# A change to a kernel

A Trainium2 kernel in raw Bass. Each change is traced through the code before it is run; then its result is given, and at the end why.

## The inputs

The reference program's inputs, by name, type and shape:

~~~text
x: float32 [8, 56, 128]
ctx_512: float32 [8, 1500, 64]
L0_attn_Wq: float32 [128, 128]
L0_attn_bq: float32 [128]
L0_attn_Wk: float32 [128, 128]
L0_attn_bk: float32 [128]
L0_attn_Wv: float32 [128, 128]
L0_attn_bv: float32 [128]
L0_attn_Wo: float32 [128, 128]
L0_attn_bo: float32 [128]
L0_xattn_ln1_g: float32 [128]
L0_xattn_ln1_b: float32 [128]
L0_xattn_ln2_g: float32 [128]
L0_xattn_ln2_b: float32 [128]
L0_xattn_a1_wq: float32 [16, 128, 32]
L0_xattn_a1_wk: float32 [16, 128, 32]
L0_xattn_a1_wv: float32 [16, 128, 32]
L0_xattn_a1_li1_w: float32 [512, 128]
L0_xattn_a1_li1_b: float32 [128]
L0_xattn_a1_lnx_g: float32 [128]
L0_xattn_a1_lnx_b: float32 [128]
L0_xattn_a1_lny_g: float32 [128]
L0_xattn_a1_lny_b: float32 [128]
L0_xattn_a1_ln3_g: float32 [128]
L0_xattn_a1_ln3_b: float32 [128]
L0_xattn_a1_li2_w: float32 [128, 512]
L0_xattn_a1_li2_b: float32 [512]
L0_xattn_a1_li3_w: float32 [512, 128]
L0_xattn_a1_li3_b: float32 [128]
L0_xattn_a2_wq: float32 [16, 128, 32]
L0_xattn_a2_wk: float32 [16, 64, 32]
L0_xattn_a2_wv: float32 [16, 64, 32]
L0_xattn_a2_li1_w: float32 [512, 128]
L0_xattn_a2_li1_b: float32 [128]
L0_xattn_a2_lnx_g: float32 [128]
L0_xattn_a2_lnx_b: float32 [128]
L0_xattn_a2_lny_g: float32 [64]
L0_xattn_a2_lny_b: float32 [64]
L0_xattn_a2_ln3_g: float32 [128]
L0_xattn_a2_ln3_b: float32 [128]
L0_xattn_a2_li2_w: float32 [128, 512]
L0_xattn_a2_li2_b: float32 [512]
L0_xattn_a2_li3_w: float32 [512, 128]
L0_xattn_a2_li3_b: float32 [128]
L0_ffn_weight: float32 [128, 128]
L0_ffn_bias: float32 [128]
L1_attn_conv_w: float32 [128, 4]
L1_attn_gate_w: float32 [128, 128]
L1_attn_gate_b: float32 [128]
L1_attn_mlp_up_w: float32 [512, 128]
L1_attn_mlp_up_b: float32 [512]
L1_attn_mlp_down_w: float32 [128, 512]
L1_attn_mlp_down_b: float32 [128]
L1_attn_state_in_w: float32 [512, 128]
L1_attn_state_out_w: float32 [128, 512]
L1_attn_state_decay_logit: float32 [4]
L1_attn_read_bits_w: float32 [18, 128]
L1_attn_write_bits_w: float32 [18, 128]
L1_attn_qkey_w: float32 [32, 128]
L1_attn_wkey_w: float32 [32, 128]
L1_attn_value_w: float32 [32, 128]
L1_attn_mem_out_w: float32 [128, 32]
L1_attn_write_gate_w: float32 [1, 128]
L1_attn_write_gate_b: float32 [1]
L1_attn_gate_long_w: float32 [1, 128]
L1_attn_gate_long_b: float32 [1]
L1_attn_gate_mem_w: float32 [1, 128]
L1_attn_gate_mem_b: float32 [1]
L1_xattn_Wq: float32 [128, 128]
L1_xattn_bq: float32 [128]
L1_xattn_Wk: float32 [64, 128]
L1_xattn_bk: float32 [128]
L1_xattn_Wv: float32 [64, 128]
L1_xattn_bv: float32 [128]
L1_xattn_Wo: float32 [128, 128]
L1_xattn_bo: float32 [128]
L1_ffn_gate_weight: float32 [8, 128]
L1_ffn_w_gate: float32 [8, 64, 128]
L1_ffn_w_up: float32 [8, 64, 128]
L1_ffn_w_down: float32 [8, 128, 64]
L1_ffn_ws_gate: float32 [128, 128]
L1_ffn_ws_up: float32 [128, 128]
L1_ffn_ws_down: float32 [128, 128]
~~~

## The kernel

This version passes the check below. Parts that the changes do not touch are left out, as marked.

~~~python
import itertools
from contextlib import ExitStack
import concourse.bass as bass
from concourse import mybir
F32 = mybir.dt.float32
BF16 = mybir.dt.bfloat16
I32 = mybir.dt.int32
ALU = mybir.AluOpType
ACT = mybir.ActivationFunctionType
X_AXIS = mybir.AxisListType.X
XY_AXES = mybir.AxisListType.XY
BATCH, SEQ, DM, CTX, CD = 8, 56, 128, 1500, 64
N = BATCH * SEQ
NP = N + 8
HEADS, TILES = 16, 4
PAIRS = BATCH // 2
CHUNKS, CP = 12, 125
ROWT = HEADS * SEQ // 128
TBLK, TB = 3, 500
# ... lines 20 to 27 stand in the diff
WARM_D, WARM_F, WARM_G, WARM_H = 6, 72, 4, 1
MAGIC = 1.5 * 2.0 ** 23 / 8
class Signal:
    def __init__(self, sem, products):
        self.sem, self.products, self.made = sem, products, 0
# ... lines 33 to 36 left out
    def count(self, product):
        return self.products.index(product) + 1
def build(nc, packs, where, ctx512, out):
    with ExitStack() as ctx:
        def sb(name, shape, dt=F32):
            return ctx.enter_context(nc.sbuf_tensor(name, shape, dt))
        def sem(name):
# ... lines 44 to 50 stand in the diff
            return params[p][0:rows, at + lo:at + (n if hi is None else hi)]
        def col(name, j=0, rows=128):
            return par(name, j, j + 1, rows)
        psum = ctx.enter_context(nc.psum_tensor("psum", [128, 8, 512], F32))
        def bank(b, n=512, rows=128):
            return psum[0:rows, b, 0:n]
# ... lines 57 to 66 stand in the diff
        crstd = sb("crstd", [CP, 96])
        csq = params["first"][0:CP, N:N + 24 * CD].rearrange("p (a b) -> p a b", b=CD)
        xT = par("x")
        t1 = sb("t1", [128, NP])
# ... lines 71 to 84 left out
        qmem = qT[:, :, :].rearrange("p a b -> p (a b)")
        def spare(lo, shape, rows=128):
# ... lines 87 to 93 stand in the diff
                self.at = 0
            def take(self, shape, dt=F32, rows=128):
                n = 1
                for s in shape:
                    n *= s
                words = n if dt != BF16 else (n + 1) // 2
                v = scratch[0:rows, self.at:self.at + words]
                self.at += words
                assert self.at <= SCRATCH, self.at
                if dt != F32:
                    v = v.bitcast(dt)
                if len(shape) == 2:
                    v = v.rearrange("p (a b) -> p a b", b=shape[1])
                if len(shape) == 3:
                    v = v.rearrange("p (a b c) -> p a b c", b=shape[1], c=shape[2])
                return v
        R = Region()
# ... lines 111 to 116 left out
        sm16 = R.take([16])
        rc16 = R.take([16])
# ... lines 119 to 128 stand in the diff
            CR["qb", i] = R.take([896], BF16)
        CR["p"] = R.take([RING, 896])
# ... lines 131 to 133 left out
        nmx = R.take([8], BF16)
        un = kT[:, 0, 0:ROWT * CD].rearrange("p (r d) -> p r d", d=CD)
# ... lines 136 to 149 stand in the diff
        tok_ones = sem("token_ones")
# ... lines 151 to 162 stand in the diff
        cx_sum, cx_cen, cx_sq, cx_var, cx_log, cx_rstd = (
            sem("ctx_" + n) for n in ("sum", "cen", "sq", "var", "log", "rstd"))
# ... lines 165 to 172 left out
        LEAD = (slice(0, 2 * SEQ), slice(2 * SEQ, N))
# ... lines 174 to 259 left out
        a1_act = sig("self_act", [f"q{j}" for j in range(4)] + [f"v{p}" for p in pairs]
# ... lines 261 to 405 left out
        def self_pe(pe):
# ... lines 407 to 427 left out
            def scores(p):
# ... lines 429 to 444 left out
            def turned(p):
# ... lines 446 to 454 left out
            def outputs(p):
# ... lines 456 to 611 left out
        class Mlp:
# ... lines 613 to 619 left out
            def proj_pe(self, pe, w, p, groups, ready, value):
                pe.wait_ge(ready, value)
                at = parts_of(self.k)[p]
# ... lines 623 to 688 left out
                nc.vector.tensor_tensor(t1[:, 0:N], xo[:, 0:N], x[:, 0:N], ALU.add).then_inc(*self.dve.done("sum"))
# ... lines 690 to 692 left out
                dve.wait_ge(self.dve.sem, self.dve.count("sum"))
# ... lines 694 to 698 left out
        class FirstMlp:
# ... lines 700 to 703 left out
            def project_pe(self, pe, g):
                pe.wait_ge(a1_act.sem, a1_act.count(f"o{g}"))
                at = psum[:, 7, 256:368] if g == 0 else psum[:, 3, 112 * (g - 1):112 * g]
# ... lines 707 to 750 left out
            def outer_dve(self, dve, p):
                dve.wait_ge(self.pe.sem, self.pe.count(f"proj{p}"))
                at = psum[:, 7, 256:368] if p == 0 else bank(3, width(LEAD[1]))
                nc.vector.scalar_tensor_tensor(xo[:, LEAD[p]], at, col("a1_li1_b"), xa[:, LEAD[p]], ALU.add,
                                               ALU.add).then_inc(*self.dve.done(f"xo{p}"))
            def sum_dve(self, dve, p):
                dve.wait_ge(self.dve.sem, self.dve.count(f"xo{p}"))
                nc.vector.tensor_tensor(t1[:, LEAD[p]], xo[:, LEAD[p]], xa[:, LEAD[p]], ALU.add
                                        ).then_inc(*self.dve.done(f"sum{p}"))
            def residual_dve(self, dve, p):
                dve.wait_ge(self.pe.sem, self.pe.count(f"down{p}"))
# ... lines 762 to 782 stand in the diff
            return at
        def slot_of(h):
            return 8 * (h % 4 // 2) + 2 * (h // 4) + h % 2
        class Cross:
# ... lines 787 to 805 stand in the diff
                            for u in lot:
                                owner = b - 1 if u[0] in "NO" else b + 1
                                self.steps[-1][-1][-1].append((u, len(self.order), owner))
                                self.order.append((u, owner))
                self.last = [(u, len(self.order) + k, BATCH - 1)
# ... lines 811 to 830 stand in the diff
            def index(self, kind, k, b):
                return self.order.index(((kind, k), b))
            def pe_unit(self, pe, u, idx, b):
                kind, k = u
                if kind == "M" and b == 0 and (self.biased or k < 14):
# ... lines 836 to 853 stand in the diff
                            rows = slice(64 * half, 64 * half + 64)
                            h = 4 * j + r
                            mm = nc.tensor.matmul(psum[0:65, self.home(idx + half), 56 * n:56 * n + 56],
                                                  par(self.wk, 65 * h, 65 * h + 65)[rows, :],
                                                  qT[rows, j, 56 * b:56 * b + 56], start=True, stop=True)
# ... lines 859 to 881 stand in the diff
                    for r in range(4 * k, min(4 * k + 4, ROWT)):
                        mm = nc.tensor.matmul(psum[:, B, 128 * (r % 4):128 * (r % 4) + 128],
                                              nmx[:, r:r + 1].to_broadcast([128, 128]), ident16[:, :],
                                              start=True, stop=True)
                elif kind == "N":
                    if k == 0:
                        pe.wait_ge(self.mean_set, b + 1)
# ... lines 889 to 891 left out
                else:
                    pe.wait_ge(self.mean_turned, 2 * b + 2)
# ... lines 894 to 899 left out
                mm.then_inc(self.aux_ready, 1)
            def wait_low(self, pe, n):
                on_pool = low_on_pool(n)
                count = sum(low_on_pool(m) == on_pool for m in range(n + 1))
# ... lines 904 to 919 stand in the diff
                else:
# ... lines 921 to 940 stand in the diff
                pe.wait_ge(start.sem, start.count("qb3"))
                for n in range(CHUNKS * BATCH):
                    b, c, i = n // CHUNKS, n % CHUNKS, n // CHUNKS % 2
                    lots = list(self.steps[b][c])
# ... lines 945 to 955 left out
                    if n >= 2:
                        pe.wait_ge(self.probs, n - 1)
                    S = 2 + 2 * (n % 2)
# ... lines 959 to 972 stand in the diff
                    if c or not b:
# ... lines 974 to 979 left out
                if projection is not None:
                    done = self.index("O", 0, BATCH - 2)
                    pe.wait_ge(self.probs, CHUNKS * BATCH)
                    projection(0, [HALVES[0]], self.aux_freed, self.freed(done))
                    projection(1, [slice(N // 2, N - SEQ)], self.aux_freed, self.freed(done))
                if projection is None:
                    pe.wait_ge(self.probs, CHUNKS * BATCH)
# ... lines 987 to 995 left out
            def act_unit(self, act, u, idx, b):
                kind, k = u
                B, i = self.home(idx), b % 2
                if kind == "Q":
                    act.wait_ge(self.aux_ready, idx + 1)
                    if k == 0 and b >= 2:
                        act.wait_ge(self.aux_freed, self.freed(self.index("A", 1, b - 2)))
                    cols = slice(HALF * k, HALF * k + HALF)
                    if self.biased:
                        nc.scalar.activation(CR["qb", i][96:97, cols], psum[64:65, B, 0:HALF], ACT.Copy)
# ... lines 1006 to 1038 stand in the diff
                    units = list(itertools.chain(*self.steps[b][c]))
                    if c == 0 and b:
# ... lines 1041 to 1043 left out
                    act.wait_ge(self.scores, n + 1)
                    if n >= RING:
                        act.wait_ge(self.pv_done, n - RING + 1)
# ... lines 1047 to 1056 stand in the diff
                        context_square(act, 3)
                    if self is cross1 and n == 9:
# ... lines 1059 to 1061 left out
            def low_part(self, eng, ops, n, done):
                eng.wait_ge(self.probs, n + 1)
                if n >= RING:
                    eng.wait_ge(self.pv_done, n - RING + 1)
                ops.tensor_tensor(CR["pl"][0:CP, n % RING, :], CR["p"][0:CP, n % RING, :], p_high(n % RING),
                                  ALU.subtract).then_inc(done, 1)
            def dve_unit(self, dve, u, idx, b):
                kind, k = u
                B, i = self.home(idx), b % 2
                if kind == "Q":
                    dve.wait_ge(self.q_high, 2 * (b - 1) + k + 1)
                    cols = slice(HALF * k, HALF * k + HALF)
                    nc.vector.tensor_tensor(CR["qb", i][0:64, cols], bank(B, HALF, 64), CR["qa", i][0:64, cols],
                                            ALU.subtract).then_inc(self.aux_freed, 1)
                elif kind == "M":
                    dve.wait_ge(self.aux_ready, idx + 1)
                    r, t = k // TBLK, k % TBLK
                    nc.vector.tensor_reduce(mxp[:, r, t:t + 1], bank(B, TB), X_AXIS, ALU.max).then_inc(self.aux_freed, 1)
                    if k == 20:
                        dve.wait_ge(self.aux_freed, self.freed(idx))
                        nc.vector.tensor_reduce(nmx[:, 0:ROWT], mxp[:, :, :], X_AXIS, ALU.max,
                                                negate=True).then_inc(self.max_set, 1)
                elif kind == "A":
                    dve.wait_ge(self.aux_ready, idx + 1)
                    lo, hi = (0, 512) if k == 0 else (512, 896)
# ... lines 1087 to 1101 stand in the diff
                        dve.wait_ge(self.aux_ready, self.index("O", 0, b - 1) + 1)
                    lo, hi = (0, 512) if k == 0 else (512, 896)
# ... lines 1104 to 1108 left out
                    ins.then_inc(self.mean_turned, 1)
                elif kind == "O":
                    dve.wait_ge(self.aux_ready, idx + 1)
                    nc.vector.tensor_copy(oT[:, :, 56 * b:56 * b + 56],
                                          psum[:, B, 0:224].rearrange("p (j t) -> p j t", t=56)
                                          ).then_inc(self.aux_freed, 1)
            def mean(self, dve, b):
                sums = psum[:, 6, 0:65 * ROWT].rearrange("p (r d) -> p r d", d=65)
                dve.wait_ge(self.pv_done, CHUNKS * (b + 1))
                nc.vector.reciprocal(rec[:, 0:ROWT], sums[:, :, 64]).then_inc(self.rec_set, 1)
                dve.wait_ge(self.rec_set, b + 1)
# ... lines 1120 to 1138 stand in the diff
                nc.vector.tensor_copy(CR["qa", 0][64:128, 0:2 * HALF], CR["qa", 0][0:64, 0:2 * HALF]
                                      ).then_inc(self.front_dve, 1)
# ... lines 1141 to 1152 stand in the diff
                    units = list(itertools.chain(*self.steps[b][c]))
                    if c == LAG - 1 and b:
                        self.mean(dve, b - 1)
                    if c != 1:
                        for unit in units:
                            self.dve_unit(dve, *unit)
# ... lines 1159 to 1166 stand in the diff
                        context_var(dve, 2 if n == 2 else 3)
# ... lines 1168 to 1174 left out
            def split_tokens(self, pool, b, k):
                i, lot = b % TOKENS, slice(6 * k, 6 * k + 6)
                at = slice(CHUNKS * b + 6 * k, CHUNKS * b + 6 * k + 6)
                src = self.src[:, at, :]
                if self is cross1:
                    nc.gpsimd.tensor_tensor(src, src, bc(crstd[:, at], CD), ALU.mult).then_inc(tok_scaled, 1)
                    pool.wait_ge(tok_scaled, 2 * b + k + 1)
                nc.gpsimd.tensor_copy(tok[i][:, lot, 64:128], src).then_inc(self.tok_high, 1)
                pool.wait_ge(self.tok_high, 2 * b + k + 1)
                nc.gpsimd.tensor_tensor(tok[i][:, lot, 0:64], src, tok[i][:, lot, 64:128],
                                        ALU.subtract).then_inc(self.tok_set, 1)
            def run_pool(self, pool):
                for n in range(CHUNKS * BATCH):
# ... lines 1188 to 1205 stand in the diff
        ln_c = sig("norms_c_dve", ["x20", "x21", "x30", "x31", "r30", "r31", "yr", "x40", "x41", "x50", "x51", "x60", "x61"])
        q2, q3 = (sig(n + "_pe", ["qa0", "qa1"] + [f"qb{j}" for j in range(4)]) for n in ("q2", "q3"))
# ... lines 1208 to 1210 left out
        cross1 = Cross("cross1", nrm, "a2_wk", "a2_wv", False)
        cross2 = Cross("cross2", raw, "x_wk", "x_wv", True)
        REST = (3, 1, 7, 3)
        def lead_queries_pe(pe, w, x, ready, s):
            if w == "x_wq":
                pe.wait_ge(loaded["fifth"], 16 * PIECES)
            pe.wait_ge(*ready[0])
            for j in range(4):
                at = psum[:, 4, 112 * j:112 * j + 112] if w == "a2_wq" else psum[:, 2 + j // 2, 112 * (j % 2):112 * (j % 2) + 112]
                mm = nc.tensor.matmul(at, par(w, 128 * j, 128 * j + 128), x[:, LEAD[0]], start=True, stop=True)
                if j % 2:
                    mm.then_inc(*s.done(f"qa{j // 2}"))
# ... lines 1223 to 1321 left out
        R = Region()
        R.at = held
# ... lines 1324 to 1350 left out
        R = Region()
# ... lines 1352 to 1372 left out
        def mem_pe_run(pe):
# ... lines 1374 to 1385 left out
            for b, n in ((5, "a"), (6, "b"), (4, "c"), (3, "r")):
                rows = slice(64, 128) if n == "r" else slice(0, 64)
# ... lines 1388 to 1393 left out
            for b, l, r in ((3, fa, fb), (5, fc, fr)):
                for h in range(2):
                    for g in range(4):
                        rows, cols = slice(32 * h, 32 * h + 8), slice(112 * g, 112 * g + 112)
# ... lines 1398 to 1415 left out
            pe.wait_ge(m_dve.sem, m_dve.count("same"))
# ... lines 1417 to 1451 left out
            act.wait_ge(m_pe.sem, m_pe.count("tok"))
# ... lines 1453 to 1463 left out
            act.wait_ge(m_act.sem, m_act.count("tok"))
# ... lines 1465 to 1509 left out
        def mem_dve_run(dve):
# ... lines 1511 to 1536 left out
            dve.wait_ge(m_pe.sem, m_pe.count("same"))
            def wide(name):
                return par(name, rows=112).unsqueeze(1).to_broadcast([112, 2, 448])
            def flat(ap):
# ... lines 1541 to 1543 left out
            nc.vector.scalar_tensor_tensor(flat(er), two_banks(5), 5.0, wide("earlier"), ALU.is_gt, ALU.mult
                                           ).then_inc(*m_dve.done("er"))
            dve.wait_ge(m_dve.sem, m_dve.count("el"))
            nc.vector.tensor_reduce(cnt[0:112], el[0:112], X_AXIS, ALU.add).then_inc(*m_dve.done("count"))
            dve.wait_ge(m_dve.sem, m_dve.count("count"))
# ... lines 1549 to 1732 left out
        def _(sp):
            def in_pieces(p):
                n = packs[p].shape[1]
                for k in range(PIECES):
                    cols = slice(n * k // PIECES, n * (k + 1) // PIECES)
                    sp.dma_start(params[p][:, cols], packs[p][:, cols]).then_inc(loaded[p], 16)
            for p in ("first", "second"):
                sp.dma_start(params[p][:, :], packs[p]).then_inc(loaded[p], 16)
            for g in range(PAIRS):
                dst = raw[:, crows(g), :].rearrange("p (b c) d -> p b (c d)", b=2)
                src = ctx512[2 * g:2 * g + 2].rearrange("b (p c) d -> p b (c d)", c=CHUNKS)
                if g:
                    sp.wait_ge(a0_dve.sem, a0_dve.count(f"s{g-1}"))
                for rows in (slice(0, EVEN), slice(EVEN, CP)):
# ... lines 1747 to 1765 stand in the diff
            sp.wait_ge(stored, 32)
        @block.gpsimd
        def _(pool):
# ... lines 1769 to 1771 left out
            nc.gpsimd.memset(pr_[:, :, :], 0.0).then_inc(pads_set, 1)
# ... lines 1773 to 1781 stand in the diff
            nc.gpsimd.tensor_tensor(keys, keys, par("lnyg2").unsqueeze(1).to_broadcast([128, HEADS, CD]), ALU.mult
# ... lines 1783 to 1785 left out
            pool.wait_ge(a1_dve.sem, a1_dve.count(f"p{PAIRS-1}"))
# ... lines 1787 to 1789 left out
            pool.wait_ge(cross1.tok_set, 2)
            pool.wait_ge(a1_act.sem, a1_act.count(f"o{PAIRS-1}"))
# ... lines 1792 to 1799 left out
            pool.wait_ge(cross2.tok_set, 1)
# ... lines 1801 to 1815 left out
        def _(act):
# ... lines 1817 to 1821 left out
            act.wait_ge(loaded["third"], 16 * PIECES)
# ... lines 1823 to 1830 left out
            tables("gelu_and_others")
# ... lines 1832 to 1837 stand in the diff
            rstd_act(act, 4, 1)
            sq_act(act, 5, 1)
# ... lines 1840 to 1854 left out
            act.wait_ge(bq_scaled, 1)
# ... lines 1856 to 1861 stand in the diff
            ln_act(act, 12)
# ... lines 1863 to 1865 left out
        def _(dve):
# ... lines 1867 to 1871 left out
            dve.wait_ge(loaded["third"], 16 * PIECES)
            norm_dve(dve, 2, xn, ln_a, "xn", "a1_lnx_g", "a1_lnx_b")
            dve.wait_ge(ln_a.sem, ln_a.count("xn1"))
# ... lines 1875 to 1883 stand in the diff
            norm_part(dve, 5, 0, xn, ln_b, "xn", "a2_lnx_g", "a2_lnx_b")
            cross1.front_dve_run(dve, {
# ... lines 1886 to 1900 left out
            nc.vector.tensor_tensor(t1[:, 0:N], xo[:, 0:N], x2[:, 0:N], ALU.add).then_inc(*ln_c.done("yr"))
# ... lines 1902 to 1917 left out
            for p, cols in enumerate(HALVES):
                dve.wait_ge(x_pe.sem, p + 1)
                nc.vector.scalar_tensor_tensor(t1[:, cols], var(12, p), x_bias[:, :], x2[:, cols], ALU.add,
                                               ALU.add).then_inc(*x_dve.done(f"sum{p}"))
# ... lines 1922 to 1925 left out
        def _(pe):
            attn0_pe(pe)
# ... lines 1928 to 1934 stand in the diff
            cen_pe(pe, 4, 0, t1, both(mlp1.dve, "res"))
# ... lines 1936 to 2015 left out
    same = (a // 56) == (b // 56)
# ... lines 2017 to 2053 left out
def _packs(i):
# ... lines 2055 to 2058 left out
    def rows(v, n=128):
# ... lines 2060 to 2103 left out
    A = "L1_attn_"
# ... lines 2105 to 2117 left out
    for at, n in ((0, "write"), (64, "read")):
# ... lines 2119 to 2123 left out
    fifth = {}
# ... lines 2125 to 2135 left out
    fifth["e_gate"] = i[E + "w_gate"].reshape(512, 128).T
    fifth["e_up"] = i[E + "w_up"].reshape(512, 128).T
# ... lines 2138 to 2145 stand in the diff
            a = fit(a)
# ... lines 2147 to 2151 left out
def kernel(**inputs):
# ... lines 2153 to 2157 left out
    packed, where = _packs(inputs)
# ... lines 2159 to 2169 left out
~~~

## The check

Each version is built for the chip and then run in the instruction-level simulator with its race detector on. The run must end, and the outputs must be finite and agree with the reference within bounds. A version can fail by a data race, a semaphore race, a deadlock, NaN or inf, wrong values, a read of memory that it has not written, or a refusal by the build. The simulator fills memory that was never written with NaN and refuses most reads of bytes that still belong to an earlier tile.

## Change 1, to the kernel above

~~~diff
--- before.py
+++ after.py
@@ -20,8 +20,7 @@
 HALF = N
 FP6_MAX = 7.5
 RING = 4
-TOKENS = 4
-TURNED = 2
+TOKENS = 3
 PIECES = 4
 EVEN = CP // 16 * 16
 WARM, WARM2 = 2, 8
@@ -44,7 +43,7 @@
             return ctx.enter_context(nc.semaphore(name))
         def sig(name, products):
             return Signal(sem(name), products)
-        params = {p: sb("w_" + p, list(a.shape)) for p, a in packs.items() if p not in ("fifth", "turned")}
+        params = {p: sb("w_" + p, list(a.shape)) for p, a in packs.items() if p != "fifth"}
         params["fifth"] = params["third"][:, 0:packs["fifth"].shape[1]]
         def par(name, lo=0, hi=None, rows=128):
             p, at, n = where[name]
@@ -57,10 +56,11 @@
         raw = sb("raw", [CP, BATCH * CHUNKS, CD])
         normed = sb("nrm", [128, BATCH * CHUNKS, CD])
         nrm = normed[0:CP]
-        flat = normed[:, :, :].rearrange("p a b -> p (a b)")
-        turned = [flat[:, CTX * i:CTX * i + CTX] for i in range(TURNED)]
-        tokmem = sb("tok", [CP, TOKENS, CHUNKS * 129 // 2])
-        tok = [tokmem[:, i, :].bitcast(BF16).rearrange("p (c d) -> p c d", d=129) for i in range(TOKENS)]
+        tokmem = sb("tok", [128, TOKENS, CHUNKS * 64])
+        token_rows = [tokmem[:, i, :].bitcast(BF16) for i in range(TOKENS)]
+        tok = [t[0:CP].rearrange("p (c d) -> p c d", d=128) for t in token_rows]
+        highmem = sb("tok_high", [CP, TOKENS, CHUNKS * 65 // 2])
+        tok1 = [highmem[:, i, :].bitcast(BF16).rearrange("p (c d) -> p c d", d=65) for i in range(TOKENS)]
         ident16 = sb("ident16", [128, 128], BF16)
         csum = sb("csum", [CP, 96])
         cvar = sb("cvar", [CP, 96])
@@ -87,7 +87,7 @@
             n = shape[0] * (shape[1] if len(shape) > 1 else 1)
             v = qmem[0:rows, lo:lo + n]
             return v.rearrange("p (a b) -> p a b", b=shape[1]) if len(shape) > 1 else v
-        SCRATCH = 11600
+        SCRATCH = 11200
         scratch = sb("scratch", [128, SCRATCH])
         class Region:
             def __init__(self):
@@ -119,10 +119,8 @@
         R = Region()
         CR = {}
         for i in range(2):
-            CR["ya", i] = R.take([CTX], BF16)
-            CR["yb", i] = R.take([CTX], BF16)
-        for n, at in (("ya", CTX * TURNED), ("yb", CTX * TURNED + CTX // 2)):
-            CR[n, 2] = flat[:, at:at + CTX // 2].bitcast(BF16)
+            CR["ya", i] = R.take([CHUNKS * 128], BF16)
+            CR["yb", i] = R.take([CHUNKS * 128], BF16)
         held = R.at
         for i in range(2):
             CR["qa", i] = R.take([896], BF16)
@@ -136,14 +134,11 @@
         rec = R.take([8])
         def p_high(slot):
             return CR["p"][0:CP, slot, :].bitcast(BF16).rearrange("p (n two) -> p n two", two=2)[:, :, 1]
-        def tokens_of(ap, k):
-            return ap[:, 6 * CP * k:6 * CP * (k + 1)].rearrange("p (c t) -> p c t", t=CP)
-        def yT_bank(b):
-            return psum[:, b, 0:378].bitcast(BF16).rearrange("p (c t) -> p c t", t=126)
-        loaded = {p: sem("loaded_" + p) for p in packs if p != "turned"}
+        def chunks_of(ap):
+            return ap.rearrange("p (c t) -> p c t", t=128)
+        loaded = {p: sem("loaded_" + p) for p in packs}
         raw_loaded = [sem(f"raw_loaded{g}") for g in range(PAIRS)]
         stored = sem("stored")
-        turned_loaded = [sem(f"turned_loaded{i}") for i in range(TURNED)]
         ln_cen, ln_sq, ln_var, ln_log, ln_rstd = (
             [sem(f"ln_{n}{p}") for p in range(2)] for n in ("cen", "sq", "var", "log", "rstd"))
         own_log, own_rstd = sem("own_log"), sem("own_rstd")
@@ -151,12 +146,12 @@
         tok_scaled = sem("token_scaled")
         y_ones = sem("y_ones")
         def y_ones_set(pool, biased):
-            for i in range(2 + biased):
+            for i in range(2):
                 nc.gpsimd.memset(CR["yb", i][64:97 if biased else 65, :], 1.0).then_inc(y_ones, 1)
                 pool.wait_ge(y_ones, 2 * biased + i + 1)
             for i in range(2 * biased):
                 nc.gpsimd.memset(CR["qb", i][64:96, :], 0.0).then_inc(y_ones, 1)
-                pool.wait_ge(y_ones, 6 + i)
+                pool.wait_ge(y_ones, 5 + i)
         pads_set = sem("pads_set")
         key_scaled = sem("key_weights_scaled")
         warm_set = sem("warm_set")
@@ -762,21 +757,18 @@
                 dve.wait_ge(self.dve.sem, self.dve.count(f"sum{p}"))
                 nc.vector.scalar_tensor_tensor(t1[:, LEAD[p]], down_sum(3, p), col("a1_li3_b"), t1[:, LEAD[p]], ALU.add,
                                                ALU.add).then_inc(*self.dve.done(f"res{p}"))
-        FRONT = [("T", 0), ("T", 1), ("Q", 0), ("Q", 1)] + [("M", u) for u in range(21)] + [("A", 0), ("A", 1)]
+        FRONT = [("Q", 0), ("Q", 1)] + [("M", u) for u in range(21)] + [("A", 0), ("A", 1)]
         LAG = 2
         SIDE = (0, 1, 7)
         def low_on_pool(n):
-            return n % 2 == 0 if n >= CHUNKS * (BATCH - 1) + 3 else n % CHUNKS not in (0, 1, 11)
-        def placement(front, outputs, turns):
+            return n % 2 == 0 if n >= CHUNKS * (BATCH - 1) + 3 else n % CHUNKS not in (0, 1, 2)
+        def placement(front, outputs):
             at = [[] for _ in range(CHUNKS)]
             if front:
-                if turns:
-                    at[0] += [[FRONT[0]]]
-                    at[1] += [[FRONT[1]]]
-                at[2] += [FRONT[2:4]]
+                at[2] += [FRONT[0:2]]
                 for c in range(4, 11):
-                    at[c] += [[u] for u in FRONT[3 * c - 8:3 * c - 5]]
-                at[11] += [[], [FRONT[25]], [FRONT[26]]]
+                    at[c] += [[u] for u in FRONT[3 * c - 10:3 * c - 7]]
+                at[11] += [[], [FRONT[23]], [FRONT[24]]]
             if outputs:
                 at[3] += [[], [("N", 0)], [("N", 1)]]
                 at[5] += [[("O", 0)]]
@@ -787,19 +779,17 @@
             def __init__(self, tag, src, wk, wv, biased):
                 self.tag, self.src, self.wk, self.wv, self.biased = tag, src, wk, wv, biased
                 (self.aux_ready, self.aux_freed, self.scores, self.probs, self.pv_done, self.mean_turned, self.tok_high,
-                 self.tok_set, self.ya_set, self.yb_set, self.q_high, self.max_set, self.rec_set, self.mean_set, self.low_dve,
+                 self.tok_set, self.tok1_set, self.ya_in, self.yb_in, self.q_high, self.max_set, self.rec_set, self.mean_set, self.low_dve,
                  self.low_pool, self.front_act, self.front_dve, self.front_low) = (
                     sem(f"{tag}_{n}") for n in (
-                        "aux_ready", "aux_freed", "scores", "probs", "pv", "mean_turned", "tok_high", "tok_set",
-                        "ya_set", "yb_set", "q_high", "max_set", "rec_set", "mean_set", "low_dve", "low_pool",
+                        "aux_ready", "aux_freed", "scores", "probs", "pv", "mean_turned", "tok_high", "tok_set", "tok1_set",
+                        "ya_in", "yb_in", "q_high", "max_set", "rec_set", "mean_set", "low_dve", "low_pool",
                         "front_act", "front_dve", "front_low"))
-                self.turns = 0 if biased else 2
-                self.front = FRONT[2 - self.turns:]
-                self.order = [(u, 0) for u in self.front]
+                self.order = [(u, 0) for u in FRONT]
                 self.steps = []
                 for b in range(BATCH):
                     self.steps.append([])
-                    for lots in placement(b < BATCH - 1, b > 0, self.turns):
+                    for lots in placement(b < BATCH - 1, b > 0):
                         self.steps[-1].append([])
                         for lot in lots:
                             self.steps[-1][-1].append([])
@@ -811,20 +801,16 @@
                              for k, u in enumerate([("N", 0), ("N", 1), ("O", 0)])]
                 self.order += [(u, b) for u, _, b in self.last]
             def freed(self, idx):
-                return sum(u[0] not in "TN" and (u[0], b) != ("Q", 0) for u, b in self.order[:idx + 1])
+                return sum(u[0] != "N" and (u[0], b) != ("Q", 0) for u, b in self.order[:idx + 1])
             def home(self, idx):
                 kind, k = self.order[idx][0]
-                if idx >= len(self.front):
+                if idx >= len(FRONT):
                     return SIDE[idx % 3]
-                turns, queries, maxima = ((), (4, 5), (0, 6, 4)) if self.biased else ((2, 6), (5, 0), (4, 5, 0))
-                return turns[k] if kind == "T" else queries[k] if kind == "Q" else maxima[(idx - self.turns - 2) % 3]
-            def context_of(self, b):
-                return (0, 2, 1)[b % 3] if self.biased else b % 2
+                queries, maxima = ((4, 5), (0, 6, 4)) if self.biased else ((5, 0), (4, 5, 0))
+                return queries[k] if kind == "Q" else maxima[(idx - 2) % 3]
             def wait_freed(self, eng, idx):
                 u, b = self.order[idx]
-                if u[0] == "T":
-                    eng.wait_ge(self.yb_set, 2 * b + u[1] + 1)
-                elif u[0] == "N":
+                if u[0] == "N":
                     eng.wait_ge(self.mean_turned, 2 * b + u[1] + 1)
                 else:
                     eng.wait_ge(self.aux_freed, self.freed(idx))
@@ -836,18 +822,16 @@
                     keep_warm(3 if k else 8, 2 if self.biased else 6)
                 if kind == "Q" and k:
                     return
-                if idx >= self.turns + 5:
+                if idx >= 5:
                     self.wait_freed(pe, idx - 3)
-                elif idx == self.turns + 3 and not self.biased:
+                elif idx == 3 and not self.biased:
                     pe.wait_ge(self.front_low, 1)
-                elif idx == self.turns + 4:
+                elif idx == 4:
                     pe.wait_ge(self.front_low, 1 if self.biased else 2)
                 B, i = self.home(idx), b % 2
                 if kind == "Q":
                     if b:
                         self.wait_freed(pe, idx - 2)
-                    else:
-                        pe.wait_ge(self.yb_set, 2)
                     for n in range(8):
                         for half in range(2):
                             j, r = n // 2, 2 * half + n % 2
@@ -859,23 +843,18 @@
                             if n == 7:
                                 mm.then_inc(self.aux_ready, 1)
                     return
-                elif kind == "T":
-                    pe.wait_ge(self.tok_set, 2 * b + k + 1)
-                    for c in range(6):
-                        mm = nc.tensor.transpose(yT_bank(B)[:, c, 0:CP], tok[b % TOKENS][:, 6 * k + c, 0:128],
-                                                 ident16[0:CP, 0:CP])
                 elif kind == "M":
                     if k == 0:
-                        pe.wait_ge(self.yb_set, 2 * (b + 1))
+                        pe.wait_ge(self.ya_in, 16 * (b + 1))
                         if b:
                             pe.wait_ge(self.q_high, 2 * b)
                         else:
                             pe.wait_ge(self.front_dve, 2)
                         if b < 3:
-                            pe.wait_ge(y_ones, 7 if self.biased else 2)
+                            pe.wait_ge(y_ones, 6 if self.biased else 2)
                     r, t = k // TBLK, k % TBLK
                     mm = nc.tensor.matmul(bank(B, TB), CR["qa", i][:, 128 * r:128 * r + 128],
-                                          CR["ya", self.context_of(b)][:, TB * t:TB * t + TB], start=True, stop=True)
+                                          chunks_of(CR["ya", i])[:, 4 * t:4 * t + 4, 0:CP], start=True, stop=True)
                 elif kind == "A":
                     if k == 0:
                         pe.wait_ge(self.max_set, b + 1)
@@ -904,16 +883,18 @@
                 pe.wait_ge(self.low_pool if on_pool else self.low_dve, count)
             def pv(self, pe, n, half):
                 b, c = n // CHUNKS, n % CHUNKS
-                t = tok[b % TOKENS]
+                t, t1 = tok[b % TOKENS], tok1[b % TOKENS]
                 sums = 6
                 if half == 0:
                     pe.wait_ge(self.probs, n + 1)
                     if c == 0 and b:
                         pe.wait_ge(self.mean_set, b)
+                    if c == 0:
+                        pe.wait_ge(self.tok1_set, 2 * b + 2)
                     high = p_high(n % RING)
                     for r in range(ROWT):
                         rows = high[:, 128 * r:128 * r + 128]
-                        nc.tensor.matmul(psum[:, sums, 65 * r:65 * r + 65], rows, t[:, c, 64:129],
+                        nc.tensor.matmul(psum[:, sums, 65 * r:65 * r + 65], rows, t1[:, c, :],
                                          start=(c == 0 and r == 0), stop=False, skip_group_check=True)
                         nc.tensor.matmul(psum[:, sums, 65 * r:65 * r + 64], rows, t[:, c, 0:64],
                                          start=False, stop=False, skip_group_check=True)
@@ -921,20 +902,17 @@
                     self.wait_low(pe, n)
                     for r in range(ROWT):
                         mm = nc.tensor.matmul(psum[:, sums, 65 * r:65 * r + 65],
-                                              CR["pl"][0:CP, n % RING, 128 * r:128 * r + 128], t[:, c, 64:129],
+                                              CR["pl"][0:CP, n % RING, 128 * r:128 * r + 128], t1[:, c, :],
                                               start=False, stop=(c == CHUNKS - 1), skip_group_check=True)
                     mm.then_inc(self.pv_done, 1)
-            def tokens_pe(self, pe):
-                for k, u in enumerate(self.front[0:self.turns]):
-                    self.pe_unit(pe, u, k, 0)
             def front_pe(self, pe, act_done, dve_done, beside):
                 pe.wait_ge(act_done.sem, act_done.count("qa"))
                 if dve_done is not None:
                     pe.wait_ge(dve_done.sem, dve_done.count("qa"))
                 if self is cross1:
                     pe.wait_ge(key_scaled, 1)
-                for k, u in enumerate(FRONT[2:]):
-                    self.pe_unit(pe, u, k + self.turns, 0)
+                for k, u in enumerate(FRONT):
+                    self.pe_unit(pe, u, k, 0)
                     for step in beside.get(u, ()):
                         step()
             def run_pe(self, pe, start, projection=None):
@@ -959,14 +937,13 @@
                     if n < 2:
                         self.wait_freed(pe, self.index("A", 1, 0))
                     below = 97 if self.biased else 65
-                    y = self.context_of(b)
-                    for lhs, rhs, rows in ((CR["ya", y], CR["qa", i], 128), (CR["yb", y], CR["qb", i], below)):
+                    for lhs, rhs, rows in ((CR["ya", i], CR["qa", i], 128), (CR["yb", i], CR["qb", i], below)):
                         if c == 0 and rows != 128:
                             self.wait_freed(pe, self.index("A", 1, b))
-                            pe.wait_ge(self.yb_set, 2 * (b + 1))
+                            pe.wait_ge(self.yb_in, 16 * (b + 1))
                             pe.wait_ge(self.front_low, 2)
                         for f in range(2):
-                            mm = nc.tensor.matmul(bank(S + f, HALF, CP), lhs[0:rows, CP * c:CP * c + CP],
+                            mm = nc.tensor.matmul(bank(S + f, HALF), lhs[0:rows, 128 * c:128 * c + 128],
                                                   rhs[0:rows, HALF * f:HALF * f + HALF],
                                                   start=(rows == 128), stop=(rows != 128), skip_group_check=True)
                     mm.then_inc(self.scores, 1)
@@ -1006,33 +983,22 @@
                     nc.scalar.activation(CR["qa", i][0:64, cols], bank(B, HALF, 64), ACT.Copy)
                     ins = nc.scalar.activation(CR["qa", i][64:128, cols], bank(B, HALF, 64), ACT.Copy)
                     ins.then_inc(self.q_high, 1)
-                elif kind == "T":
-                    act.wait_ge(self.aux_ready, idx + 1)
-                    nc.scalar.activation(tokens_of(CR["ya", i][:, :], k), yT_bank(B)[:, :, 0:CP], ACT.Copy
-                                         ).then_inc(self.ya_set, 1)
             def front_high_act(self, act):
-                act.wait_ge(self.aux_ready, self.turns + 1)
-                nc.scalar.activation(CR["qa", 0][0:64, 0:HALF], bank(self.home(self.turns), HALF, 64), ACT.Copy
+                act.wait_ge(self.aux_ready, 1)
+                nc.scalar.activation(CR["qa", 0][0:64, 0:HALF], bank(self.home(0), HALF, 64), ACT.Copy
                                      ).then_inc(self.front_act, 1)
                 if self.biased:
-                    nc.scalar.activation(CR["qb", 0][96:97, 0:HALF], psum[64:65, self.home(self.turns), 0:HALF], ACT.Copy
+                    nc.scalar.activation(CR["qb", 0][96:97, 0:HALF], psum[64:65, self.home(0), 0:HALF], ACT.Copy
                                          ).then_inc(self.front_act, 1)
                     act.wait_ge(self.front_dve, 1)
-                    nc.scalar.activation(CR["qb", 0][96:97, HALF:2 * HALF], psum[64:65, self.home(self.turns + 1), 0:HALF], ACT.Copy
+                    nc.scalar.activation(CR["qb", 0][96:97, HALF:2 * HALF], psum[64:65, self.home(1), 0:HALF], ACT.Copy
                                          ).then_inc(self.front_act, 1)
-            def context_act(self, act, b, k):
-                y, cols, t = self.context_of(b), slice(CTX // 2 * k, CTX // 2 * (k + 1)), turned[b % TURNED]
-                if k == 0:
-                    act.wait_ge(turned_loaded[b % TURNED], 16 * (b // TURNED + 1))
-                nc.scalar.activation(CR["ya", y][64:128, cols], t[64:128, cols], ACT.Copy)
-                nc.scalar.activation(CR["yb", y][0:64, cols], t[0:64, cols], ACT.Copy).then_inc(self.ya_set, 1)
-            def context_low(self, eng, ops, b, k):
-                y, cols = self.context_of(b), slice(CTX // 2 * k, CTX // 2 * (k + 1))
-                eng.wait_ge(self.ya_set, 2 * b + k + 1)
-                if b >= 2:
-                    eng.wait_ge(self.yb_set, 2 * b + k)
-                ops.tensor_tensor(CR["ya", y][0:64, cols], turned[b % TURNED][0:64, cols], CR["yb", y][0:64, cols],
-                                  ALU.subtract).then_inc(self.yb_set, 1)
+            def high_act(self, act, b, k):
+                lot = slice(6 * k, 6 * k + 6)
+                act.wait_ge(self.tok_high, 2 * b + k + 1)
+                act.wait_ge(tok_ones, 2 * TOKENS + 1)
+                nc.scalar.activation(tok1[b % TOKENS][:, lot, 0:64], tok[b % TOKENS][:, lot, 64:128], ACT.Copy
+                                     ).then_inc(self.tok1_set, 1)
             def run_act(self, act):
                 for n in range(CHUNKS * BATCH):
                     b, c = n // CHUNKS, n % CHUNKS
@@ -1047,10 +1013,10 @@
                     S = 2 + 2 * (n % 2)
                     nc.scalar.activation(CR["p"][0:CP, n % RING, :].rearrange("p (f n) -> p f n", f=2),
                                          psum[0:CP, S:S + 2, 0:HALF], ACT.Exp).then_inc(self.probs, 1)
-                    if self is cross1 and b == BATCH - 1 and c in (2, 4, 6, 8):
-                        cross2.context_act(act, (c - 2) // 4, (c - 2) // 2 % 2)
-                    if self is cross2 and b < BATCH - 2 and c in (4, 6):
-                        self.context_act(act, b + 2, c // 2 - 2)
+                    if n in (0, 1):
+                        self.high_act(act, 1, n)
+                    if c in (5, 6) and b < BATCH - 2:
+                        self.high_act(act, b + 2, c - 5)
                     if self is cross1 and n == CHUNKS + 4:
                         decay_act(act)
                     if self is cross1 and n == 4:
@@ -1087,15 +1053,11 @@
                     shift, below = CR["qb", i][64:65, lo:hi], psum[64:65, B, 0:hi - lo]
                     if self.biased:
                         if b < 2:
-                            dve.wait_ge(y_ones, 7)
+                            dve.wait_ge(y_ones, 6)
                         nc.vector.tensor_tensor(shift, below, CR["qb", i][96:97, lo:hi], ALU.subtract
                                                 ).then_inc(self.aux_freed, 1)
                     else:
                         nc.vector.tensor_copy(shift, below).then_inc(self.aux_freed, 1)
-                elif kind == "T":
-                    dve.wait_ge(self.ya_set, 2 * b + k + 1)
-                    nc.vector.tensor_copy(tokens_of(CR["yb", i][0:64, :], k), yT_bank(B)[64:128, :, 0:CP]
-                                          ).then_inc(self.yb_set, 1)
                 elif kind == "N":
                     dve.wait_ge(self.aux_ready, idx + 1)
                     if k == 0 and b:
@@ -1120,19 +1082,14 @@
                 if b:
                     dve.wait_ge(self.aux_ready, self.index("N", 1, b - 1) + 1)
                 nc.vector.tensor_tensor(un, sums[:, :, 0:64], bc(rec[:, 0:ROWT], 64), ALU.mult).then_inc(self.mean_set, 1)
-            def tokens_dve(self, dve, k):
-                dve.wait_ge(self.aux_ready, k + 1)
-                nc.vector.tensor_copy(tokens_of(CR["ya", 0][:, :], k), yT_bank(self.home(k))[:, :, 0:CP]
-                                      ).then_inc(self.ya_set, 1)
-                self.dve_unit(dve, FRONT[k], k, 0)
             def front_low_dve(self, dve, k):
                 dve.wait_ge(self.front_act, 2 + k if self.biased else 1)
                 cols = slice(HALF * k, HALF * k + HALF)
-                nc.vector.tensor_tensor(CR["qb", 0][0:64, cols], bank(self.home(self.turns + k), HALF, 64), CR["qa", 0][0:64, cols],
+                nc.vector.tensor_tensor(CR["qb", 0][0:64, cols], bank(self.home(k), HALF, 64), CR["qa", 0][0:64, cols],
                                         ALU.subtract).then_inc(self.front_low, 1)
             def front_dve_run(self, dve, beside):
-                dve.wait_ge(self.aux_ready, self.turns + 2)
-                nc.vector.tensor_copy(CR["qa", 0][0:64, HALF:2 * HALF], bank(self.home(self.turns + 1), HALF, 64)
+                dve.wait_ge(self.aux_ready, 2)
+                nc.vector.tensor_copy(CR["qa", 0][0:64, HALF:2 * HALF], bank(self.home(1), HALF, 64)
                                       ).then_inc(self.front_dve, 1)
                 dve.wait_ge(self.front_act, 1)
                 dve.wait_ge(self.front_dve, 1)
@@ -1141,12 +1098,12 @@
                 self.front_low_dve(dve, 0)
                 if not self.biased:
                     self.front_low_dve(dve, 1)
-                for k, u in enumerate(FRONT[4:]):
+                for k, u in enumerate(FRONT[2:]):
                     for step in beside.get(u, ()):
                         step()
                     if self.biased and u == ("A", 0):
                         self.front_low_dve(dve, 1)
-                    self.dve_unit(dve, u, k + self.turns + 2, 0)
+                    self.dve_unit(dve, u, k + 2, 0)
             def run_dve(self, dve, projected=None):
                 for n in range(CHUNKS * BATCH):
                     b, c = n // CHUNKS, n % CHUNKS
@@ -1159,8 +1116,6 @@
                         units = []
                     if not low_on_pool(n):
                         self.low_part(dve, nc.vector, n, self.low_dve)
-                    if self is cross1 and b == BATCH - 1 and c in (3, 5, 7, 9):
-                        cross2.context_low(dve, nc.vector, (c - 3) // 4, (c - 3) // 2 % 2)
                     if self is cross1 and n == CHUNKS + 8:
                         decay_dve(dve)
                     if self is cross1 and n in (2, 6):
@@ -1188,18 +1143,20 @@
                     b, c = n // CHUNKS, n % CHUNKS
                     if low_on_pool(n):
                         self.low_part(pool, nc.gpsimd, n, self.low_pool)
-                    if self is cross2 and b < BATCH - 2 and c in (5, 8):
-                        self.context_low(pool, nc.gpsimd, b + 2, c // 3 - 1)
-                    if c == 0 and b < BATCH - 2:
-                        if b == 0:
-                            self.split_tokens(pool, 2, 0)
-                        self.split_tokens(pool, b + 2, 1)
-                    if c == CHUNKS - 1 and b < BATCH - 3:
+                    if c in (1, 2) and b < BATCH - 2:
                         if b:
                             pool.wait_ge(self.pv_done, CHUNKS * b)
-                        if self is cross1 and b == 1:
+                        if self is cross1 and b == 2:
                             pool.wait_ge(cx_rstd, 2)
-                        self.split_tokens(pool, b + 3, 0)
+                        self.split_tokens(pool, b + 2, c - 1)
+            def turn_tokens(self, sp, b):
+                sp.wait_ge(self.tok_set, 2 * b + 2)
+                if b >= 2:
+                    sp.wait_ge(self.scores, CHUNKS * (b - 1))
+                sp.dma_start_transpose(chunks_of(CR["ya", b % 2]), token_rows[b % TOKENS]
+                                       ).then_inc(self.ya_in, 16)
+                sp.wait_ge(self.ya_in, 16 * (b + 1))
+                sp.dma_start(CR["yb", b % 2][0:64, :], CR["ya", b % 2][64:128, :]).then_inc(self.yb_in, 16)
             def total_units(self):
                 return self.freed(len(self.order) - 1)
         ln_b = sig("norms_b_dve", ["xb0", "xn0", "xb1", "xn1"])
@@ -1747,19 +1704,18 @@
                     sp.dma_start(dst[rows], src[rows]).then_inc(raw_loaded[g], 16)
             sp.wait_ge(a0_dve.sem, a0_dve.count(f"s{PAIRS-1}"))
             in_pieces("third")
+            sp.wait_ge(a1_act.sem, a1_act.count(f"o{PAIRS-1}"))
+            sp.wait_ge(tok_ones, 2 * TOKENS + 1)
+            cross1.turn_tokens(sp, 0)
+            cross1.turn_tokens(sp, 1)
             sp.wait_ge(mlp1.dve.sem, mlp1.dve.count("res1"))
             in_pieces("fourth")
-            def turned_in(b):
-                sp.dma_start(turned[b % TURNED], packs["turned"][:, CTX * b:CTX * b + CTX]
-                             ).then_inc(turned_loaded[b % TURNED], 16)
-            sp.wait_ge(cross1.tok_set, 2 * BATCH)
-            for b in range(TURNED):
-                turned_in(b)
+            for b in range(2, BATCH):
+                cross1.turn_tokens(sp, b)
             sp.wait_ge(mlp2.dve.sem, mlp2.dve.count("res1"))
             in_pieces("fifth")
-            for b in range(TURNED, BATCH):
-                sp.wait_ge(cross2.yb_set, 2 * (b - TURNED + 1))
-                turned_in(b)
+            for b in range(BATCH):
+                cross2.turn_tokens(sp, b)
             for p, cols in enumerate(HALVES):
                 sp.wait_ge(*both(ln_c, "x6")[p])
                 sp.dma_start(out[:, cols], t2[:, cols]).then_inc(stored, 16)
@@ -1773,9 +1729,11 @@
             context_pool(pool)
             nc.gpsimd.tensor_copy(ident16[:, :], par("ident")).then_inc(tok_ones, 1)
             for i in range(TOKENS):
-                pool.wait_ge(tok_ones, i + 1)
-                nc.gpsimd.memset(tok[i][:, :, 128:129], 1.0).then_inc(tok_ones, 1)
-            pool.wait_ge(tok_ones, TOKENS + 1)
+                pool.wait_ge(tok_ones, 2 * i + 1)
+                nc.gpsimd.memset(token_rows[i][96:128, :], 0.0).then_inc(tok_ones, 1)
+                pool.wait_ge(tok_ones, 2 * i + 2)
+                nc.gpsimd.memset(tok1[i][:, :, 64:65], 1.0).then_inc(tok_ones, 1)
+            pool.wait_ge(tok_ones, 2 * TOKENS + 1)
             pool.wait_ge(loaded["third"], 16 * PIECES)
             pool.wait_ge(*both(ln_a, "yn")[1])
             keys = par("a2_wk").rearrange("p (h d) -> p h d", d=65)[:, :, 0:64]
@@ -1832,6 +1790,8 @@
             lead_queries_act(act, 32.0 ** -0.5, q2, q2_act, False)
             mlp1.large_act(act, (0, 1))
             cross1.front_high_act(act)
+            for k in range(2):
+                cross1.high_act(act, 0, k)
             mlp1.large_act(act, (2, 3))
             tables(LN_EXP)
             sq_act(act, 4, 1)
@@ -1856,6 +1816,8 @@
             lead_queries_act(act, 8.0 ** -0.5, q3, q3_act, True)
             sq_act(act, 11, 1)
             cross2.front_high_act(act)
+            for k in range(2):
+                cross2.high_act(act, 0, k)
             rstd_act(act, 11, 1)
             rest_queries_act(act, 8.0 ** -0.5, q3, q3_act, True)
             cross2.run_act(act)
@@ -1875,9 +1837,7 @@
             norm_dve(dve, 2, yn, ln_a, "yn", "a1_lny_g", "a1_lny_b")
             self_dve(dve)
             mlp1.outer_dve(dve, 1)
-            cross1.tokens_dve(dve, 0)
             mlp1.residual_dve(dve, 0)
-            cross1.tokens_dve(dve, 1)
             norm_part(dve, 4, 0, xa, ln_b, "xb", "ln2_g", "ln2_b")
             norm_part(dve, 3, 1, xn, mlp1.dve, "h", "a1_ln3_g", "a1_ln3_b")
             mlp1.sum_dve(dve, 1)
@@ -1928,7 +1888,6 @@
             ln_pe(pe, 0, t1, both(a0_dve, "sum"))
             ln_pe(pe, 2, xa, both(ln_a, "xa"))
             self_pe(pe)
-            cross1.tokens_pe(pe)
             mlp1.lead_down_pe(pe)
             cen_pe(pe, 3, 1, xo, both(mlp1.dve, "xo"))
             keep_warm(6, 3)
@@ -2138,8 +2097,7 @@
     fifth["e_down"] = _row_tiles(i[E + "w_down"].transpose(0, 2, 1).reshape(512, 128))
     fifth["s_gate"], fifth["s_up"], fifth["s_down"] = (i[E + n].T for n in ("ws_gate", "ws_up", "ws_down"))
     fifth["expert_rows"], fifth["lower_index"] = c["expert_rows"], c["lower_index"]
-    context = np.asarray(i["ctx_512"]).reshape(BATCH, CP, CHUNKS, CD).transpose(3, 0, 2, 1).reshape(CD, BATCH * CTX)
-    out, where = {"turned": np.ascontiguousarray(np.concatenate([context, context], 0))}, {}
+    out, where = {}, {}
     for p, pack in (("first", first), ("second", second), ("third", third), ("fourth", fourth), ("fifth", fifth)):
         at, cols = 0, []
         for n, a in pack.items():
~~~

### Trace

1. The diff, hunk by hunk.
 - Constants: `TOKENS` 4→3, `TURNED` removed.
 - `tokmem` becomes `[128, 3, 768]` words, viewed as `token_rows` and `tok`. New `highmem`/`tok1` is 65 wide. `SCRATCH` 11600→11200.
 - `ya`/`yb` hold 1536 bf16 in two slots; slot 2 goes.
 - `turned_loaded` goes; `y_ones` ends at 2, then 6. `FRONT` loses T. Pool's low parts skip c = 0, 1, 2.
 - `ya_set`/`yb_set` become `ya_in`/`yb_in`; `tok1_set` is new.
 - M, scores and pv read the new layouts.
 - ACT gains `high_act`; Pool splits b+2 at c = 1, 2; SP gains `turn_tokens`.
 - The host pack `turned` goes.

2. Space. `tok` was 4·774 = 3096 words. It is now 3·768 + 3·390 = 3474 words, +378, and scratch falls by 400, so the total falls by 22 words per partition. For the CR region: 4·768 = 3072, `qa`/`qb` 4·448 = 1792, `p` 3584, giving 8448. A bf16 `pl` of 4·896 adds 1792 and `usb` 896, giving 11136, and the small buffers are tens of words. The other regions' sums are left out.

3. Layout. `token_rows[i]` is `[128, 1536]` bf16. The transpose to `[128, 12, 128]` puts column 128c+d of token row t at partition d, chunk c, column t. Partitions 0:64 are then the low parts and 64:128 the high parts. `CR["yb"][0:64] <- CR["ya"][64:128]` gives high parts, the same roles the T units gave. M reads 4 chunks of 125 = 500 = `TB`. Scores read all 128 columns but `Exp` reads only `psum[0:CP]`. This closes.

4. Are source rows 125..127 written? `memset(token_rows[i][96:128, :], 0.0)` writes them before the splits overwrite rows 96..124. Pool waits for `tok_ones` ≥ 7 (ident 1, then 2 per slot, 1+6 = 7), and SP waits for `2 * TOKENS + 1` = 7. No NaN enters there. `tok1` column 64 is set in the same loop and ACT waits for 7 before `tok1_set`, so PE inherits it.

5. Transpose legality. The Trainium skill's DMA page asks for an HWDGE issuer, an SBUF destination, a 2-byte dtype and partitions in multiples of 16. SP, SBUF, bf16 and 128 satisfy these. It also asks for 32-byte alignment: slot strides are 3072 bytes, but the base addresses are unseen. Only SP transposes, so two transposing streams never meet.

6. Units. `FRONT` has 25 entries. `placement`: c=4 takes 2:5, c=7 takes 11:14, c=10 takes 20:23, and c=11 takes 23 and 24. All 25 are placed. Homes for cross1: Q in 5, 0; M0 idx 2→4, M1 idx 3→5 after `front_low` 1, M2 idx 4→0 after `front_low` 2, M3 idx 5→4 after `freed(2)` = 1. This closes. The removed `yb_set` 2 wait before Q left no reader behind: banks 2 and 6 are no longer used by T.

7. Slot reuse of `tok`. Split of b+2 writes slot (b+2)%3 = (b-1)%3 after `pv_done` ≥ 12b, so batch b-1 is consumed. b=0 writes slot 2, fresh in cross1. b=5 writes batch 7 in slot 1 (batch 4) after 60. `high_act(b+2)` waits for `tok_high`, so it inherits that wait. Does pv see the low halves? pv waits only for `tok1_set` 2b+2, but the batch's M waited for `ya_in` 16(b+1), and SP waited there for `tok_set` 2b+2. Ordered. Cross2's first splits write slots 0 and 1, last used by cross1 batches 6 and 7; their Pool waits are left out.

8. Progress. M of batch b+1 runs at step b, c=4, and needs `turn_tokens(b+1)`, which waits for `scores` 12b, the end of batch b-1. Pool's split at c=1 of b needs `pv_done` 12b, issued by PE around step 12b+1 or 12b+2. ACT needs `tok_high` at c=5. The last is b=5: SP waits for `scores` 72 before batch 7. No cycle appears in the printed lines.

9. `y_ones`: cross1 makes 1, 2; cross2 makes 3, 4 (waits 2+i+1) and then 5, 6 (waits `5 + i`). PE and DVE wait for 6. Consistent.

10. `ya_in`. Each transpose adds 16 and SP waits for `16 * (b + 1)` before its next DMA on that semaphore. Two are never in flight together. Closed by `sp.wait_ge(self.ya_in, 16 * (b + 1))`.

11. `yb_in`. After that wait SP issues `sp.dma_start(CR["yb", b % 2][0:64, :], ...).then_inc(self.yb_in, 16)`, with no wait on `yb_in` anywhere on SP. For cross1, turn 0 issues yb copy 0. Turn 1 then waits for `tok_set` 4 and `ya_in` 32 and issues yb copy 1. Does anything between them imply that copy 0 landed? `ya_in` 32 speaks for transpose 1 only. For b = 2 SP waits for `scores` 12, reached after PE waited for `yb_in` 16, which covers copy 0 but not copy 1. For b = 7 it waits for `scores` 72, which covers copies up to 5, while copy 6 may still be open.

12. The matching wait is `pe.wait_ge(self.yb_in, 16 * (b + 1))`. For b=0 it is 16, while copies 0 and 1 may both be in flight, each adding up to 16 single steps. The Trainium skill's DMA page ("Why a DMA increments its semaphore by 16") says a shared semaphore's wait can be filled by the later DMA's early engines, and completion is not FIFO per issuing engine. So 16 can be met by a mix, and PE can read `yb` slot 0 before it has landed.

13. Do other printed DMA semaphores share this shape? `loaded[...]` of the packs loaded by `in_pieces` is waited for at `16 * PIECES`, the whole, and `stored` at 32, the whole. The removed `turned_loaded` had one semaphore per slot, refilled only after `yb_set`. The partial wait on `yb_in` is the sole exception, so nothing printed shows that the check tolerates it.

14. Low parts: `low_on_pool` changes, and both `run_dve` and `run_pool` use it, as does the count in `wait_low`. A `pl` slot waits for `pv_done` n-3. Closed.

15. Weighing. The layout, unit order and slot reuse hold as printed. The standing fault is `yb_in`: increments of two unordered DMAs against a wait at a partial total, beginning with copies 0 and 1 of cross1. In timing the first copy would normally land well before the second is issued, so values would likely be right; the outcome depends on whether the race check treats DMAs of one queue as ordered. The forecast is a semaphore race, with real doubt. Secondary risks are cross2's unseen early splits into slot 1 and the unseen region sizes against 11200.

Verdict before the run: it fails with a semaphore race (chance of passing: 42 in 100).

### Result

The version passed the check.

## Why change 1 passed

A near version failed with a data race:

~~~text
RaceCondition: Serialization hazard (Pool instruction with Q7 core 6 writing SBUF partitions 96-111 then Pool instruction with Q7 core 0 writing SBUF partitions 96-111): the earlier instruction is Pool instruction #19 and engine Pool is only synchronized with Pool instructions through #18 when the current instruction issues; two Q7 cores both reading, or both writing, the same 16 SBUF partitions at the same time can corrupt data and hang the Pool engine (seen on trn2 hardware). Make the Pool engine wait for the earlier instruction's completion before it issues the current one.
Earlier instruction:
[cut]
~~~

From that version to this one:

~~~diff
--- before.py
+++ after.py
@@ -1730,5 +1730,7 @@
             nc.gpsimd.tensor_copy(ident16[:, :], par("ident")).then_inc(tok_ones, 1)
             for i in range(TOKENS):
+                pool.wait_ge(tok_ones, 2 * i + 1)
                 nc.gpsimd.memset(token_rows[i][96:128, :], 0.0).then_inc(tok_ones, 1)
+                pool.wait_ge(tok_ones, 2 * i + 2)
                 nc.gpsimd.memset(tok1[i][:, :, 64:65], 1.0).then_inc(tok_ones, 1)
             pool.wait_ge(tok_ones, 2 * TOKENS + 1)
@@ -1789,4 +1791,6 @@
             mlp1.large_act(act, (0, 1))
             cross1.front_high_act(act)
+            for k in range(2):
+                cross1.high_act(act, 0, k)
             mlp1.large_act(act, (2, 3))
             tables(LN_EXP)
@@ -1813,4 +1817,6 @@
             sq_act(act, 11, 1)
             cross2.front_high_act(act)
+            for k in range(2):
+                cross2.high_act(act, 0, k)
             rstd_act(act, 11, 1)
             rest_queries_act(act, 8.0 ** -0.5, q3, q3_act, True)
~~~

It could break most easily where Pool prepares the token buffers. `ident16[:, :]` and `tok1[i][:, :, 64:65]` start at partition 0, so Q7 core 6 writes partitions 96-111. `token_rows[i][96:128, :]` starts at 96, so core 0 writes those same partitions. The message states the rule: Pool must wait for the earlier instruction before issuing the next one. The GPSIMD page agrees that consecutive Pool instructions are no barrier between cores.

The near version lacked `pool.wait_ge(tok_ones, 2 * i + 1)` and `pool.wait_ge(tok_ones, 2 * i + 2)`. Its pair is likely the `ident16` copy and the first `token_rows` memset, the first neighbours of that kind. The added waits take 1 to 6 and the closing wait takes 7, matching one copy and six memsets.

The near version also lacked `cross1.high_act(act, 0, k)` and its `cross2` twin. ACT would then make 14 `tok1_set` increments per `Cross`, although batch 7 waits for 16, and batch 0's count of 2 could be met by batch 1's copies. The run stopped before showing this (not run). The passing version makes 2 + 2 + 12 = 16.

The trace in hindsight. Step 11 went wrong in "`ya_in` 32 speaks for transpose 1 only". Transpose 1 is issued on SP after `yb` copy 0. The DMA page says an engine's semaphore increment lands only after every earlier write from that engine, across queues. If the transpose uses all 16 engines, as its 128 partitions suggest, `sp.wait_ge(self.ya_in, 16 * (b + 1))` also covers the previous `yb` copy before the next is issued. Steps 12 and 15 carried the error on. The transpose's engine count is not shown, so the order on a chip is likely, not settled (not run). How the checker orders these DMAs is not shown either.

Step 4 visited the memsets but checked only their final count of 7 and the NaN question. It never compared start partitions 96 and 0 between Pool neighbours. No step counted `tok1_set` from batch 0, where `cross1.high_act(act, 0, k)` supplies the first two increments.

To carry over. When a change adds neighbouring Pool instructions whose operands start at different partitions, map each operand's Q7 cores from its start and check for a completion wait between them. Before calling two DMAs on one semaphore unordered, check whether a full wait on a DMA issued between them, on the same engines, already covers the earlier one.
